# A change to a kernel

A Trainium2 kernel in raw Bass. Each change is traced through the code before it is run; then its result is given, and at the end why.

## The inputs

From the reference program:

~~~python
kernel_name = 'mk_early_fusion_d1_tok_img1024_r4_4a9458'
~~~

The reference program's inputs, by name, type and shape:

~~~text
x: float32 [64, 3, 64, 64]
txt: float32 [64, 128, 256]
L0_tok_W: float32 [256, 768]
L0_tok_b: float32 [256]
L0_tok_pos_emb: float32 [16, 256]
L0_attn_qkv_w: float32 [768, 256]
L0_attn_qkv_b: float32 [768]
L0_attn_fc_w: float32 [256, 256]
L0_attn_fc_b: float32 [256]
L0_ffn_w_ln1: float32 [256]
L0_ffn_Wq: float32 [256, 1024]
L0_ffn_Wkva: float32 [256, 64]
L0_ffn_Wkvb: float32 [32, 512]
L0_ffn_Wo: float32 [1024, 256]
L0_ffn_w_ln2: float32 [256]
L0_ffn_Wgate: float32 [256, 8]
L0_ffn_expert_bias: float32 [8]
L0_ffn_Wg: float32 [8, 256, 128]
L0_ffn_Wu: float32 [8, 256, 128]
L0_ffn_Wd: float32 [8, 128, 256]
L0_ffn_sWg: float32 [1, 256, 128]
L0_ffn_sWu: float32 [1, 256, 128]
L0_ffn_sWd: float32 [1, 128, 256]
~~~

## The kernel

This version passes the check below. Parts that the changes do not touch are left out, as marked.

~~~python
from contextlib import ExitStack
import numpy as np
import concourse.bass as bass
from concourse import mybir
F32 = mybir.dt.float32
F32R = mybir.dt.float32r
BF16 = mybir.dt.bfloat16
ALU = mybir.AluOpType
ACT = mybir.ActivationFunctionType
AX = mybir.AxisListType
P = 128
SEQS, IMG_TOK, TXT_TOK, D = 64, 16, 128, 256
T = IMG_TOK + TXT_TOK
DT = D // P
HEADS, GROUPS, HPG = 16, 4, 4
Q = 32
REM = T - P
PAD_T = P + Q
HD1 = D // HEADS
SPLIT = 6
# ... lines 21 to 25 left out
EXPERTS, ALL_E, TOPK, INNER = 8, 9, 2, 128
NEG = -1.0e30
CHUNK = 512
def need(engine, semaphore, value):
    if isinstance(value, int) and value <= 0:
        return
    engine.wait_ge(semaphore, value)
# ... lines 33 to 49 left out
def embed_phase(nc, dram, embedded, seqs):
# ... lines 51 to 53 left out
    with ExitStack() as ctx:
        sb = lambda name, shape, dt=F32: ctx.enter_context(nc.sbuf_tensor(name, shape, dt))
# ... lines 56 to 61 left out
        with nc.Block() as block:
# ... lines 63 to 82 left out
            def _(dve):
                n = width // IMG_TOK
                for c in range(chunks):
                    dve.wait_ge(sem["product"], c + 1)
                    for t in range(DT):
                        last = dve.scalar_tensor_tensor(
# ... lines 89 to 91 left out
                    last.then_inc(sem["embedded"], 1)
def attn1_phase(nc, dram, embedded, h1_scratch, seqs):
    with ExitStack() as ctx:
        sb = lambda name, shape, dt=F32: ctx.enter_context(nc.sbuf_tensor(name, shape, dt))
# ... lines 96 to 106 left out
        onehot_f = sb("a_onehot_f", [40, HEADS, P])
        onehot_rem_f = sb("a_onehot_rem_f", [41, HEADS, Q])
        onehot = sb("a_onehot", [40, HEADS, P], BF16)
        onehot_rem = sb("a_onehot_rem", [41, HEADS, Q], BF16)
# ... lines 111 to 126 left out
        stacks = [sb(f"a_stacks{i}", [SPLIT * HD1, 2 * HEADS * T + Q - REM], BF16) for i in range(2)]
        spill = [nc.dram_tensor(f"a_spill{i}", [PARTS, P, GROUPS * T], BF16).ap() for i in range(2)]
        v_main = [sb(f"a_v{i}", [P, HEADS, Q]) for i in range(2)]
        v_rem = [sb(f"a_vrem{i}", [P, GROUPS, P]) for i in range(2)]
        nmax = sb("a_nmax", [P, HEADS + GROUPS])
        nmax_parts = sb("a_nmax_parts", [P, 2, HEADS + GROUPS], BF16)
# ... lines 133 to 141 left out
        ps = ctx.enter_context(nc.psum_tensor("a_psum", [P, 8, 512], F32))
        sem = names(ctx, nc, "a", "weights const xload xs mean xc sq sqs var lnv rstd xn xnr res q qk c1 r1 c2 c3 spill0 spill1 spill2 stack "
                    "v vout vr vrout s max nm1 nm2 nmt nt st exp pv ou z lnz rz ot fc h1 store")
        EV = sem
        heads = range(HPG)
        def stacked(p, which, h, a, b):
            at = ((h % HPG * 2 + which) * GROUPS + h // HPG) * T
            return stacks[p][:, at + a:at + b]
# ... lines 150 to 163 left out
        def stack(sp, n, q):
            row, plane, src = GROUPS * T, P * GROUPS * T, spill[q]
            def write(part, made):
                if part == 0:
                    need_all(sp, (EV[made], 2 * n + 2), (EV["stack"], 16 * STACKS * (n - 1)))
# ... lines 169 to 171 left out
            def read(slot, a, b):
                dst = stacks[q][slot * HD1:(slot + 1) * HD1, 0:2 * HEADS * T].rearrange("d (j w c) -> d j w c", w=2, j=HPG)
                if a == b:
                    sp.dma_start(dst.rearrange("d j w c -> d (j w) c"),
                                 bass.AP(tensor=src.tensor, offset=src.offset + a * plane,
                                         ap=[[row, HD1], [HD1 * row, 2 * HPG], [1, row]])).then_inc(EV["stack"], 16)
                else:
                    for w, part in enumerate((a, b)):
                        sp.dma_start(dst[:, :, w, :],
                                     bass.AP(tensor=src.tensor, offset=src.offset + part * plane + w * HD1 * row,
                                             ap=[[row, HD1], [Q * row, HPG], [1, row]])).then_inc(EV["stack"], 16)
            write(0, "c1")
            write(1, "c2")
            need_all(sp, (EV["spill0"], 16 * (n + 1)), (EV["st"], GROUPS * (n - 1)))
# ... lines 186 to 227 left out
        def scores(pe, s, p, g):
            if g == 0:
                pe.wait_ge(EV["stack"], 16 * STACKS * (s + 1))
# ... lines 231 to 240 left out
            for j in heads:
                h = HPG * g + j
                mm = pe.matmul(b[Q * j:Q * j + Q, 0, 2 * T:3 * T], stacked(p, 0, h, P, PAD_T), stacked(p, 1, h, 0, T),
# ... lines 244 to 250 left out
        def scores_t(pe, s, p, g, v_read=None):
# ... lines 252 to 256 left out
            if g == 1:
                pe.wait_ge(EV["vout"], v_read)
# ... lines 259 to 265 left out
            for j in heads:
                h = HPG * g + j
                o = b[Q * j:Q * j + Q, 0, 2 * T:3 * T]
                pe.matmul(o, stacked(p, 1, h, P, PAD_T), stacked(p, 0, h, 0, T), start=True, stop=False)
                mm = pe.matmul(o, onehot_rem[:, h, :], nt[:, j, :], start=False, stop=True)
            mm.then_inc(EV["st"], 1)
        def weigh(pe, s, p, g):
# ... lines 273 to 281 left out
            for j in heads:
                mm = pe.matmul(b[Q * j:Q * j + Q], v_main[p][:, HPG * g + j, :], prob[g % 2][:, j, :],
# ... lines 284 to 292 left out
        def centre(dve, n, q):
            dve.wait_ge(EV["mean"], n + 1)
            dve.tensor_tensor(xc[:], x[q][:], spread(ps[:, 7, 0:T], 1, DT), ALU.subtract).then_inc(EV["xc"], 1)
# ... lines 296 to 305 left out
        def v_out(dve, n, q):
            dve.wait_ge(EV["v"], n + 1)
            dve.tensor_tensor(v_main[q][:, :, 0:HD1], ps[:, 4, 0:D].rearrange("p (h d) -> p h d", d=HD1),
                              bv[:].rearrange("p (h d) -> p h d", d=HD1), ALU.add).then_inc(EV["vout"], 1)
        def v_rem_out(dve, n, q):
            dve.wait_ge(EV["vr"], n + 1)
            for j in heads:
                r = slice(Q * j, Q * j + Q)
                last = dve.scalar_tensor_tensor(
                    out=v_rem[q][r, :, Q * j:Q * j + HD1],
# ... lines 316 to 319 left out
            last.then_inc(EV["vrout"], 1)
        def maxima(dve, s, g):
# ... lines 322 to 325 left out
            dve.tensor_reduce(nmax[:, HEADS + g:HEADS + g + 1], b[:, 0, 2 * T:3 * T], AX.X, ALU.max,
                              negate=True).then_inc(EV["max"], 1)
        def split_max(dve, s):
# ... lines 329 to 331 left out
            dve.tensor_tensor(nmax_parts[:, 1, :], nmax[:], nmax_parts[:, 0, :], ALU.subtract).then_inc(EV["nm2"], 1)
# ... lines 333 to 337 left out
        def sums(dve, s, g):
# ... lines 339 to 341 left out
            dve.stream_shuffle(z[:, g, :], ou[:, g, :], [HD1 + i % HD1 for i in range(Q)]).then_inc(EV["z"], 1)
        def residual(dve, s, p):
# ... lines 344 to 346 left out
            for t in range(DT):
                last = dve.scalar_tensor_tensor(out=h1[p][:, t, :], in0=ps[:, 6, t * T:(t + 1) * T],
                                                scalar=fcb[:, t:t + 1], in1=res[p][:, t, :], op0=ALU.add, op1=ALU.add)
            last.then_inc(EV["h1"], 1)
# ... lines 351 to 358 left out
        def repeat_last(act, n):
            act.wait_ge(EV["xn"], n + 1)
            act.activation(xn_rem[:].rearrange("p t (r j) -> p t r j", j=REM), spread(xn[:, :, P:T], 2, P // REM),
                           ACT.Copy).then_inc(EV["xnr"], 1)
        def first_part(act, n, which):
            act.wait_ge(EV["qk"], 2 * n + which + 1)
            need(act, EV["stack"], 16 * STACKS * n)
            act.activation(parts[0][:, which], qk[:, which], ACT.Copy).then_inc(EV["c1"], 1)
        def second_part(act, n, which):
            act.wait_ge(EV["r1"], 2 * n + which + 1)
            act.activation(parts[1][:, which], rest[:, which], ACT.Copy).then_inc(EV["c2"], 1)
        def max_rows(act, s):
            act.wait_ge(EV["nmt"], s + 1)
            act.activation(nt[0:40, :, 0:P], spread(ps[0:40, 7, 0:P], 1, HPG), ACT.Copy, scale=nt_rows[:, 0:1])
            act.activation(nt[0:40, :, P:T], ps[0:40, 7, 0:P].rearrange("p (j q) -> p j q", q=Q)[:, :, 0:REM],
                           ACT.Copy, scale=nt_rows[:, 1:2]).then_inc(EV["nt"], 1)
        def exps(act, s, g):
            act.wait_ge(EV["st"], GROUPS * s + g + 1)
# ... lines 377 to 396 left out
        def rest_one(pool, n, which):
            pool.wait_ge(EV["c1"], 2 * n + which + 1)
            pool.tensor_tensor(rest[:, which], qk[:, which], parts[0][:, which], ALU.subtract).then_inc(EV["r1"], 1)
        def third_part(pool, n, which):
            pool.wait_ge(EV["c2"], 2 * n + which + 1)
            pool.tensor_tensor(parts[2][:, which], rest[:, which], parts[1][:, which], ALU.subtract).then_inc(EV["c3"], 1)
# ... lines 403 to 416 left out
        with nc.Block() as block:
            @block.sync
            def _(sp):
# ... lines 420 to 424 left out
                stack(sp, 0, 0)
                def step(s, p, first, has_next, has_norm):
                    if has_norm:
                        load_x(sp, s + 2, p)
                    if has_next:
                        stack(sp, s + 1, 1 - p)
# ... lines 431 to 436 left out
            def _(pe):
# ... lines 438 to 447 left out
                def step(s, p, first, has_next, has_norm):
                    n, m = s + 1, s + 2
                    if has_next:
# ... lines 451 to 456 left out
                    if has_next:
                        project_v(pe, n)
                        project_v_rem(pe, n)
                    turn_max(pe, s, m if has_next else n)
# ... lines 461 to 465 left out
                    scores_t(pe, s, p, 1, m if has_next else n)
# ... lines 467 to 477 left out
            def _(dve):
# ... lines 479 to 483 left out
                for i in range(2):
                    dve.memset(stacks[i][:, 2 * HEADS * T:], 0.0)
                dve.memset(nt[Q:], 1.0)
                dve.memset(nt[0:Q], 0.0).then_inc(sem["const"], 1)
# ... lines 488 to 501 left out
                for i in range(2):
                    for j in heads:
                        r = slice(Q * j, Q * j + Q)
                        last = dve.tensor_copy(v_rem[i][r, :, Q * j + HD1:Q * j + Q],
                                               spread(spread(rem_mask[r, 0], 1, GROUPS), 2, HD1))
                last.then_inc(sem["const"], 1)
# ... lines 508 to 510 left out
                def step(s, p, first, has_next, has_norm):
# ... lines 512 to 514 left out
                    if has_next:
# ... lines 516 to 522 left out
                    if has_next:
# ... lines 524 to 539 left out
            def _(act):
# ... lines 541 to 551 left out
                def step(s, p, first, has_next, has_norm):
# ... lines 553 to 555 left out
                    if has_next:
# ... lines 557 to 574 left out
            def _(pool):
# ... lines 576 to 584 left out
                def step(s, p, first, has_next, has_norm):
# ... lines 586 to 590 left out
                    if has_next:
# ... lines 592 to 600 left out
def attn2_phase(nc, dram, h1_scratch, x2_scratch, seqs):
    with ExitStack() as ctx:
        sb = lambda name, shape, dt=F32: ctx.enter_context(nc.sbuf_tensor(name, shape, dt))
        RT = HPG + 1
# ... lines 605 to 609 left out
        wq_rope = sb("b_wq_rope", [P, DT, GROUPS, P])
        wkva = sb("b_wkva", [P, DT, P])
        w_ln = sb("b_w_ln", [P, DT])
        rope_cos = sb("b_rope_cos", [P, RT, T])
        rope_sin = sb("b_rope_sin", [P, RT, T])
        ones_avg = sb("b_ones_avg", [P, P])
        ones = sb("b_ones", [P, Q])
        eps = sb("b_eps", [P, 1])
        waited = sb("b_waited", [1, 1])
        masks_f = sb("b_masks_f", [P, 2 * P + T + REM])
        masks = sb("b_masks", [P, 2 * P + T + REM], BF16)
        mask_main, mask_main_t = masks[:, 0:P], masks[:, P:2 * P]
        mask_rem, mask_rem_t = masks[:, 2 * P:2 * P + T], masks[0:REM, 2 * P + T:]
        ident_f = sb("b_ident_f", [P, P])
        ident = sb("b_ident", [P, P], BF16)
        onehot_f = sb("b_onehot_f", [40, HEADS + GROUPS, P])
        onehot = sb("b_onehot", [40, HEADS + GROUPS, P], BF16)
        x = [sb(f"b_x{i}", [P, DT, T]) for i in range(2)]
        xs = sb("b_xs", [P, T])
        xc = sb("b_xc", [P, DT, T])
        sq = sb("b_sq", [P, DT, T])
        sqs = sb("b_sqs", [P, T])
        ln_var = sb("b_ln_var", [P, T])
        rstd = sb("b_rstd", [P, T])
        norm_a = sb("b_norm_a", [P, T])
        norm_b = sb("b_norm_b", [P, T])
        ln_rms = sb("b_ln_rms", [P, T])
        inv_rms = sb("b_inv_rms", [P, T])
# ... lines 638 to 652 stand in the diff
        nmax_parts = sb("b_nmax_parts", [P, 2, HEADS + GROUPS], BF16)
        nt = sb("b_nt", [40, P], BF16)
        prob = [sb(f"b_prob{i}", [P, HPG, P]) for i in range(2)]
        prob_q = sb("b_prob_q", [P, GROUPS, HPG, REM])
        prob_qq = sb("b_prob_qq", [REM, GROUPS, HPG, REM])
        ouz = sb("b_ouz", [P, 2, GROUPS, T])
        lnz = sb("b_lnz", [P, GROUPS, T])
        rz = sb("b_rz", [P, GROUPS, T])
        ot = sb("b_ot", [P, GROUPS, T])
# ... lines 662 to 674 stand in the diff
            token = n * T
            need_all(sp, (EV["xc"], n - 1), (EV["xload"], 16 * n))
            sp.dma_start(x[q][:], h1_scratch[:, :, bass.ds(token, T)]).then_inc(EV["xload"], 16)
        def stack(sp, n, q):
            for slot, (made, src) in enumerate((("qnh", nope[0]), ("rhi", roped_hi[q]), ("qnl", nope[1]), ("rlo", roped_lo[q]))):
                if slot == 0:
                    need_all(sp, (EV["expr_in"], n - 1), (EV["st"], GROUPS * (n - 1)), (EV[made], n + 1))
                else:
                    sp.wait_ge(EV[made], n + 1)
                for j in range(HPG):
                    sp.dma_start(stacks[q][Q * slot:Q * slot + Q, j * GROUPS * T:(j + 1) * GROUPS * T].bitcast(F32),
                                 src[Q * j:Q * j + Q, 0:GROUPS, :].rearrange("p g j -> p (g j)").bitcast(F32)).then_inc(EV["stack"], 16)
        def store_x2(sp, s, p):
            token = s * T
            need_all(sp, (EV["x2"], s + 1), (EV["store"], 16 * (s + 1)))
            sp.dma_start(x2_scratch[:, :, bass.ds(token, T)], x2[p][:]).then_inc(EV["store"], 16)
        def mean(pe, n):
            pe.wait_ge(EV["xs"], n + 1)
            need(pe, EV["nt"], n - 1)
            pe.matmul(ps[:, 6, 0:T], ones_avg[:], xs[:], start=True, stop=True).then_inc(EV["mean"], 1)
        def var(pe, n):
            pe.wait_ge(EV["sqs"], n + 1)
            pe.wait_ge(EV["xc"], n + 1)
            pe.matmul(ps[:, 6, 0:T], ones_avg[:], sqs[:], start=True, stop=True).then_inc(EV["var"], 1)
        def project_nope(pe, n):
            pe.wait_ge(EV["raw"], n + 1)
            for g in range(GROUPS):
                for k in range(DT):
                    mm = pe.matmul(ps[:, 4 + g // 2, (g % 2) * T:(g % 2 + 1) * T], wq_nope[:, k, g, :], xr[:, k, :],
                                   start=(k == 0), stop=(k == DT - 1))
            mm.then_inc(EV["qn"], 1)
        def project_rope(pe, n):
            pe.wait_ge(EV["xr"], n + 1)
            need(pe, EV["exp"], GROUPS * (n - 1))
            for g in range(RT):
                for k in range(DT):
                    w = wq_rope[:, k, g, :] if g < GROUPS else wkva[:, k, :]
                    mm = pe.matmul(ps[:, 4 + g // 3, (g % 3) * T:(g % 3 + 1) * T], w, xr[:, k, :],
                                   start=(k == 0), stop=(k == DT - 1))
            mm.then_inc(EV["qr"], 1)
        def project_v(pe, n):
            pe.wait_ge(EV["qnl"], n + 1)
            for k in range(DT):
                pe.matmul(ps[:, 4, 0:LAT], xr[:, k, 0:P], wkva[:, k, 0:LAT], start=(k == 0), stop=(k == DT - 1))
            for k in range(DT):
# ... lines 720 to 740 stand in the diff
            need(pe, EV["nb"], n_var)
            pe.matmul(ps[0:40, 6, 0:P], nmax_parts[:].rearrange("p a c -> p (a c)"), ident[:],
                      start=True, stop=True).then_inc(EV["nmt"], 1)
        def scores_t(pe, s, p, G, v_read=None):
            if G == 0:
                pe.wait_ge(EV["vout"], v_read)
            need(pe, EV["exp"], GROUPS * s + G - 1)
            b = ps[:, 4 + G % 2, :]
            q = places(p)[:, HPG * G:HPG * G + HPG, 0:P]
            pe.matmul(b, ident[:], spread(mask_main_t, 1, HPG), start=True, stop=False)
            pe.matmul(b, roped_hi[p][:, GROUPS, 0:P], q, start=False, stop=False)
            pe.matmul(b, roped_lo[p][:, GROUPS, 0:P], q, start=False, stop=False)
            if G == 0:
                pe.wait_ge(EV["nt"], s + 1)
            for m in members:
                mm = pe.matmul(b[:, m * P:(m + 1) * P], onehot[:, HPG * G + m, :], nt[:], start=False, stop=(m == HPG - 1))
            mm.then_inc(EV["st"], 1)
        def scores_t_rem(pe, s, p, n_var):
            pe.wait_ge(EV["nt"], s + 1)
            pe.wait_ge(EV["nb"], n_var)
            b, bb = ps[:, 6, 0:2 * P], ps[0:REM, 6, 2 * P:4 * P]
            q = places(p)[:, :, P:T]
            rem_max = nt[:].rearrange("r (m q) -> r m q", q=Q)[:, :, 0:REM]
            w = HPG * REM
            pe.matmul(b, roped_hi[p][:, GROUPS, 0:P], q, start=True, stop=False)
            pe.matmul(b, roped_lo[p][:, GROUPS, 0:P], q, start=False, stop=False)
            for G in range(GROUPS):
                pe.matmul(b[:, G * w:(G + 1) * w], onehot[:, HEADS + G, :], rem_max, start=False, stop=(G == GROUPS - 1))
            pe.matmul(bb, roped[p][:, GROUPS, P:T], q.bitcast(F32), start=True, stop=False)
            pe.matmul(bb, ident[0:REM, 0:REM], spread(mask_rem_t, 1, HEADS), start=False, stop=False)
            for G in range(GROUPS):
                mm = pe.matmul(bb[:, G * w:(G + 1) * w], onehot[:, HEADS + G, 0:REM], rem_max, start=False, stop=(G == GROUPS - 1))
            mm.then_inc(EV["expr_in"], 1)
        def weigh(pe, s, p, G):
            pe.wait_ge(EV["exp"], GROUPS * s + G + 1)
            for m in members:
                pe.matmul(ps[Q * m:Q * m + Q, G, 0:P], v_main[p][:], prob[G % 2][:, m, :], start=True, stop=True)
            for m in members:
                mm = pe.matmul(ps[Q * m:Q * m + Q, G, P:2 * P], ones[:], prob[G % 2][:, m, :], start=True, stop=True)
            mm.then_inc(EV["pv"], 1)
        def weigh_rem(pe, s, p):
            pe.wait_ge(EV["expr"], s + 1)
            need(pe, EV["x2"], s)
            for m in members:
                for i, (v, vr) in enumerate(((v_main[p][:], v_rem[p][:]), (ones[:], ones[0:REM, :]))):
                    o = ps[Q * m:Q * m + Q, 7, i * HPG * REM:(i + 1) * HPG * REM]
                    pe.matmul(o, v, prob_q[:, :, m, :], start=True, stop=False)
                    mm = pe.matmul(o, vr, prob_qq[:, :, m, :], start=False, stop=True)
            mm.then_inc(EV["pvr"], 1)
        def project_out(pe, s):
            pe.wait_ge(EV["ot"], s + 1)
            pe.wait_ge(EV["oz"], s + 1)
            for t in range(DT):
                for G in range(GROUPS):
                    mm = pe.matmul(ps[:, 7, t * T:(t + 1) * T], wo[:, G, t * P:(t + 1) * P], ot[:, G, :],
                                   start=(G == 0), stop=(G == GROUPS - 1))
            mm.then_inc(EV["wo"], 1)
        def centre(dve, n, q):
            dve.wait_ge(EV["mean"], n + 1)
            need(dve, EV["x1"], n)
            dve.tensor_tensor(xc[:], x[q][:], spread(ps[:, 6, 0:T], 1, DT), ALU.subtract).then_inc(EV["xc"], 1)
        def rms_terms(dve, n):
            dve.wait_ge(EV["rstd"], n + 1)
            dve.tensor_tensor(norm_a[:], rstd[:], ps[:, 6, 0:T], ALU.mult).then_inc(EV["na"], 1)
            dve.wait_ge(EV["na"], n + 1)
            dve.tensor_tensor(norm_b[:], norm_a[:], rstd[:], ALU.mult).then_inc(EV["nb"], 1)
        def rms_norm(dve, n):
            dve.wait_ge(EV["ir"], n + 1)
            dve.tensor_tensor(both[:], rstd[:], inv_rms[:], ALU.mult).then_inc(EV["both"], 1)
            dve.wait_ge(EV["both"], n + 1)
            need(dve, EV["v"], n)
            for t in range(DT):
                last = dve.scalar_tensor_tensor(out=xr[:, t, :], in0=xc[:, t, :], scalar=w_ln[:, t:t + 1], in1=both[:],
# ... lines 814 to 823 stand in the diff
            dve.memset(waited[:], 0.0)
            dve.stream_shuffle(swapped[:].rearrange("p a b -> p (a b)"), raw[:].rearrange("p a b -> p (a b)"),
                               [i ^ 1 for i in range(Q)]).then_inc(EV["swap"], 1)
            dve.wait_ge(EV["swap"], n + 1)
            dve.tensor_tensor(with_sin[:], swapped[:], rope_sin[:], ALU.mult).then_inc(EV["sin"], 1)
        def rotate(dve, n, q):
            dve.wait_ge(EV["sin"], n + 1)
            dve.wait_ge(EV["cos"], n + 1)
            dve.tensor_tensor(roped[q][:], with_sin[:], with_cos[:], ALU.add).then_inc(EV["rope"], 1)
        def v_out(dve, n, q):
            dve.wait_ge(EV["v"], n + 1)
            dve.tensor_copy(v_main[q][:], ps[:, 4, 0:LAT])
            dve.tensor_copy(v_rem[q][:], ps[0:REM, 4, LAT:2 * LAT]).then_inc(EV["vout"], 1)
        def maxima(dve, s, G):
            dve.wait_ge(EV["s"], GROUPS * s + G + 1)
            dve.tensor_reduce(nmax[:, HPG * G:HPG * G + HPG], ps[:, G % 2, :].rearrange("p (m k) -> p m k", m=HPG),
                              AX.X, ALU.max, negate=True)
            dve.tensor_reduce(nmax[:, HEADS + G:HEADS + G + 1], ps[:, 2 + G % 2, 0:T], AX.X, ALU.max,
                              negate=True).then_inc(EV["max"], 1)
        def split_max(dve, s):
            dve.wait_ge(EV["max"], GROUPS * (s + 1))
            dve.tensor_copy(nmax_parts[:, 0, :], nmax[:]).then_inc(EV["nm1"], 1)
            dve.wait_ge(EV["nm1"], s + 1)
            dve.tensor_tensor(nmax_parts[:, 1, :], nmax[:], nmax_parts[:, 0, :], ALU.subtract).then_inc(EV["nm2"], 1)
        def weighed_out(dve, s, G):
            dve.wait_ge(EV["pv"], GROUPS * s + G + 1)
            if G == 0:
                need(dve, EV["ot"], s)
            dve.tensor_copy(ouz[:, :, G, 0:P], ps[:, G, 0:2 * P].rearrange("p (a q) -> p a q", a=2)).then_inc(EV["ou"], 1)
        def weighed_rem_out(dve, s):
            dve.wait_ge(EV["pvr"], s + 1)
            w = HPG * REM
            for i in range(2):
                last = dve.tensor_copy(ouz[:, i, :, P:T], ps[:, 7, i * w:(i + 1) * w].rearrange("p (g q) -> p g q", q=REM))
            last.then_inc(EV["oz"], 1)
        def residual(dve, s, p):
            dve.wait_ge(EV["wo"], s + 1)
            need(dve, EV["store"], 16 * (s + 1))
            dve.wait_ge(EV["x1"], s + 1)
            dve.tensor_tensor(x2[p][:], ps[:, 7, 0:2 * T].rearrange("p (t j) -> p t j", t=DT), x1[p][:],
                              ALU.add).then_inc(EV["x2"], 1)
        def square(act, n):
            act.wait_ge(EV["xc"], n + 1)
            act.activation(sq[:], xc[:], ACT.Square).then_inc(EV["sq"], 1)
        def inv_std(act, n):
            act.wait_ge(EV["var"], n + 1)
            act.activation(ln_var[:], ps[:, 6, 0:T], ACT.Ln, bias=eps[:]).then_inc(EV["lnv"], 1)
            act.wait_ge(EV["lnv"], n + 1)
            act.activation(rstd[:], ln_var[:], ACT.Exp, scale=-0.5).then_inc(EV["rstd"], 1)
        def inv_mean_square(act, n):
            act.wait_ge(EV["nb"], n + 1)
            act.activation(ln_rms[:], norm_b[:], ACT.Ln, bias=eps[:]).then_inc(EV["lnr"], 1)
            act.wait_ge(EV["lnr"], n + 1)
            act.activation(inv_rms[:], ln_rms[:], ACT.Exp, scale=-0.5).then_inc(EV["ir"], 1)
        def nope_high(act, n):
# ... lines 879 to 893 stand in the diff
        def exps(act, s, G):
            act.wait_ge(EV["st"], GROUPS * s + G + 1)
            need(act, EV["pv"], GROUPS * s + G - 1)
            act.activation(prob[G % 2][:], ps[:, 4 + G % 2, :].rearrange("p (m q) -> p m q", m=HPG), ACT.Exp,
                           scale=0.125).then_inc(EV["exp"], 1)
        def exps_rem(act, s):
            act.wait_ge(EV["expr_in"], s + 1)
            act.activation(prob_q[:].rearrange("p a b q -> p (a b q)"), ps[:, 6, 0:2 * P], ACT.Exp, scale=0.125)
            act.activation(prob_qq[:].rearrange("p a b q -> p (a b q)"), ps[0:REM, 6, 2 * P:4 * P], ACT.Exp,
                           scale=0.125).then_inc(EV["expr"], 1)
        def inv_sums(act, s):
            act.wait_ge(EV["oz"], s + 1)
            act.activation(lnz[:], ouz[:, 1], ACT.Ln).then_inc(EV["lnz"], 1)
            act.wait_ge(EV["lnz"], s + 1)
            act.activation(rz[:], lnz[:], ACT.Exp, scale=-1.0).then_inc(EV["rz"], 1)
        def add_tiles(pool, n, q):
            pool.wait_ge(EV["xload"], 16 * (n + 1))
            need(pool, EV["mean"], n)
            pool.tensor_tensor(xs[:], x[q][:, 0, :], x[q][:, 1, :], ALU.add).then_inc(EV["xs"], 1)
        def add_squares(pool, n):
            pool.wait_ge(EV["sq"], n + 1)
            pool.tensor_tensor(sqs[:], sq[:, 0, :], sq[:, 1, :], ALU.add).then_inc(EV["sqs"], 1)
        def layer_norm(pool, n, q):
            pool.wait_ge(EV["rstd"], n + 1)
            need(pool, EV["x2"], n - 1)
            pool.tensor_tensor(x1[q][:], xc[:], spread(rstd[:], 1, DT), ALU.mult).then_inc(EV["x1"], 1)
        def times_cos(pool, n):
# ... lines 921 to 928 stand in the diff
                need(pool, EV["wo"], s)
            pool.tensor_tensor(ot[:], ouz[:, 0], rz[:], ALU.mult).then_inc(EV["ot"], 1)
        def each_step(engine, step):
            step(0, 0, True, True, True)
            if seqs > 4:
                with engine.Fori(0, (seqs - 4) // 2) as i:
                    step(i * 2 + 1, 1, False, True, True)
                    step(i * 2 + 2, 0, False, True, True)
            step(seqs - 3, 1, False, True, True)
            step(seqs - 2, 0, False, True, False)
            step(seqs - 1, 1, False, False, False)
        with nc.Block() as block:
            @block.sync
            def _(sp):
                for dst, name in ((wqn_t, "wqn_t"), (wkb_t, "wkb_t"), (wo_n, "wo_n"), (wq_rope, "wq_rope"), (wkva, "wkva"),
                                  (w_ln, "w_ln1"), (rope_cos, "rope_cos"), (rope_sin, "rope_sin"), (masks_f, "masks"),
                                  (ident_f, "ident"), (onehot_f, "onehot2")):
                    sp.dma_start(dst[:], dram[name]).then_inc(sem["weights"], 16)
                load_x(sp, 0, 0)
                load_x(sp, 1, 1)
                stack(sp, 0, 0)
                def step(s, p, first, has_next, has_norm):
                    if has_norm:
                        load_x(sp, s + 2, p)
                    if has_next:
                        stack(sp, s + 1, 1 - p)
                    if not first:
                        store_x2(sp, s - 1, 1 - p)
# ... lines 957 to 960 left out
            def _(pe):
                pe.wait_ge(sem["weights"], 176)
                for j in range(HPG):
                    for t in range(DT):
                        for g in range(GROUPS):
                            r = slice(Q * j, Q * j + Q)
                            pe.matmul(ps[:, j, (t * GROUPS + g) * LAT:(t * GROUPS + g + 1) * LAT],
                                      wqn_t[r, g, t * P:(t + 1) * P], wkb_t[r, g, :], start=True, stop=True)
                for j in range(HPG):
                    for g in range(GROUPS):
                        r = slice(Q * j, Q * j + Q)
                        mm = pe.matmul(ps[Q * g:Q * g + Q, 4 + j, 0:D], wkb_t[r, g, :], wo_n[r, g, :], start=True, stop=True)
# ... lines 973 to 982 left out
                def step(s, p, first, has_next, has_norm):
                    n, m = s + 1, s + 2
                    if has_next:
                        project_rope(pe, n)
                    scores(pe, s, p, 0)
                    if has_next:
                        project_nope(pe, n)
                    scores(pe, s, p, 1)
                    scores(pe, s, p, 2)
                    scores(pe, s, p, 3)
                    if has_next:
                        project_v(pe, n)
                    if not first:
                        project_out(pe, s - 1)
                    turn_max(pe, s, m if has_next else n)
                    scores_t(pe, s, p, 0, m if has_next else n)
                    if has_norm:
                        mean(pe, m)
                    scores_t(pe, s, p, 1)
                    weigh(pe, s, p, 0)
                    scores_t(pe, s, p, 2)
                    if has_norm:
                        var(pe, m)
                    weigh(pe, s, p, 1)
                    scores_t(pe, s, p, 3)
                    scores_t_rem(pe, s, p, s + 3 if has_norm else seqs)
                    weigh(pe, s, p, 2)
                    weigh(pe, s, p, 3)
                    weigh_rem(pe, s, p)
                each_step(pe, step)
                project_out(pe, seqs - 1)
            @block.vector
            def _(dve):
                dve.memset(ones_avg[:], 1.0 / D).then_inc(sem["const"], 1)
                dve.memset(ones[:], 1.0).then_inc(sem["const"], 1)
                dve.memset(eps[:], EPS)
# ... lines 1019 to 1024 stand in the diff
                dve.tensor_copy(onehot[:], onehot_f[:]).then_inc(sem["const"], 2)
                dve.wait_ge(sem["absorb"], 1)
                for j in range(HPG):
                    last = dve.tensor_copy(wq_nope[:].rearrange("p t g (j r) -> p j (t g) r", j=HPG)[:, j],
                                           ps[:, j, 0:D].rearrange("p (a r) -> p a r", r=LAT))
                last.then_inc(sem["absorbed"], 1)
                dve.tensor_copy(wo[:], ps[:, 4:8, 0:D]).then_inc(sem["absorbed"], 1)
                centre(dve, 0, 0)
                rms_terms(dve, 0)
                rms_norm(dve, 0)
                turn(dve, 0)
                rotate(dve, 0, 0)
                nope_low(dve, 0)
                v_out(dve, 0, 0)
                centre(dve, 1, 1)
                rms_terms(dve, 1)
                rms_norm(dve, 1)
                def step(s, p, first, has_next, has_norm):
                    n, m = s + 1, s + 2
                    if has_next:
                        turn(dve, n)
                    maxima(dve, s, 0)
                    if has_next:
                        rotate(dve, n, 1 - p)
                        nope_low(dve, n)
                    maxima(dve, s, 1)
                    maxima(dve, s, 2)
                    maxima(dve, s, 3)
                    split_max(dve, s)
                    if has_next:
                        v_out(dve, n, 1 - p)
                    if not first:
                        residual(dve, s - 1, 1 - p)
                    if has_norm:
                        centre(dve, m, p)
                    weighed_out(dve, s, 0)
                    if has_norm:
                        rms_terms(dve, m)
                    weighed_out(dve, s, 1)
                    if has_norm:
                        rms_norm(dve, m)
                    weighed_out(dve, s, 2)
                    weighed_out(dve, s, 3)
                    weighed_rem_out(dve, s)
                each_step(dve, step)
                residual(dve, seqs - 1, 1)
            @block.scalar
            def _(act):
                act.preload_act_table_set("natural_log_exp_and_others")
                act.wait_ge(sem["const"], 6)
                square(act, 0)
                inv_std(act, 0)
                inv_mean_square(act, 0)
                rope_raw(act, 0)
                nope_high(act, 0)
                rope_high(act, 0, 0)
                square(act, 1)
                inv_std(act, 1)
# ... lines 1083 to 1092 stand in the diff
                    exps(act, s, 0)
                    if has_norm:
                        square(act, m)
                    exps(act, s, 1)
                    if has_norm:
                        inv_std(act, m)
                    exps(act, s, 2)
                    if has_norm:
                        inv_mean_square(act, m)
                    exps(act, s, 3)
                    exps_rem(act, s)
                each_step(act, step)
                inv_sums(act, seqs - 1)
            @block.gpsimd
            def _(pool):
                add_tiles(pool, 0, 0)
                add_squares(pool, 0)
                layer_norm(pool, 0, 0)
                times_cos(pool, 0)
                rope_low(pool, 0, 0)
                add_tiles(pool, 1, 1)
                add_squares(pool, 1)
                def step(s, p, first, has_next, has_norm):
                    n, m = s + 1, s + 2
                    if not first:
                        divide(pool, s - 1)
                    if has_norm:
                        add_tiles(pool, m, p)
                    if has_next:
# ... lines 1122 to 1128 left out
def moe_phase(nc, dram, h1_scratch, x2_scratch, out_dram, tokens, width):
    chunks = tokens // width
    tiles = width // P
    with ExitStack() as ctx:
        sb = lambda name, shape, dt=F32: ctx.enter_context(nc.sbuf_tensor(name, shape, dt))
# ... lines 1134 to 1170 left out
        misc = ctx.enter_context(nc.psum_tensor("m_misc", [P, 512], F32))
# ... lines 1172 to 1234 left out
        def normalise(dve, n, q):
# ... lines 1236 to 1238 left out
            for t in range(DT):
                last = dve.scalar_tensor_tensor(out=xn[:, t, :], in0=x2[q][:, t, :], scalar=w_ln[:, t:t + 1], in1=rstd[:],
                                                op0=ALU.mult, op1=ALU.mult)
            last.then_inc(sem["xn"], 1)
        def weights_low(dve, i):
            dve.wait_ge(sem["split_hi"], i + 1)
            dve.tensor_tensor(up_parts[1][:, i], raw_up[i % 2][:], up_parts[0][:, i].bitcast(F32), ALU.subtract)
            dve.tensor_tensor(down_parts[1][:, i], raw_down[i % 2][:], down_parts[0][:, i].bitcast(F32),
                              ALU.subtract).then_inc(sem["split_lo"], 1)
        def choose(dve, n):
# ... lines 1249 to 1252 left out
            at = misc[:, 0:tiles * EXPERTS].rearrange("p (i e) -> p i e", e=EXPERTS)
            dve.tensor_tensor(logit[:], at, spread(gate_bias[:], 1, tiles), ALU.add).then_inc(route, 1)
# ... lines 1255 to 1269 left out
            dve.tensor_tensor(diff[:], top2[:], top[:], ALU.subtract).then_inc(sem["diff"], 1)
# ... lines 1271 to 1277 left out
        def shares(dve, n):
# ... lines 1279 to 1294 left out
            dve.tensor_tensor(comb_parts[:, :, 1, :], comb[:], comb_parts[:, :, 0, :].bitcast(F32), ALU.subtract).then_inc(route, 1)
# ... lines 1296 to 1306 left out
        def finish(dve, c, p):
# ... lines 1308 to 1310 left out
            for t in range(DT):
                last = dve.tensor_tensor(out[p][:, t, :], y[t][:, 0:width], both[p][:, t, :], ALU.add)
            last.then_inc(sem["out"], 1)
# ... lines 1314 to 1321 left out
        def norm_high(act, n, q):
            act.wait_ge(sem["xn"], n + 1)
            need(act, sem["gu"], ALL_E * (n - 1))
            act.activation(xn_parts[q][0][:], xn[:], ACT.Copy).then_inc(sem["xnh"], 1)
        def weights_high(act, i):
            act.wait_ge(sem[f"raw{i % 2}"], 32 * (i // 2 + 1))
            act.activation(up_parts[0][:, i], raw_up[i % 2][:], ACT.Copy)
            act.activation(down_parts[0][:, i], raw_down[i % 2][:], ACT.Copy).then_inc(sem["split_hi"], 1)
# ... lines 1330 to 1332 left out
        def share_rows(act, n, q):
            act.wait_ge(sem["combT"], n + 1)
            need(act, sem["share"], EXPERTS * (n - 1))
            act.activation(comb_rows[q][:], misc[0:2 * EXPERTS, 0:width], ACT.Copy).then_inc(sem["rows"], 1)
# ... lines 1337 to 1340 left out
        def hidden_high(act, c, p, i):
# ... lines 1342 to 1344 left out
            act.activation(hidden_parts[b][0][:], hidden[b][:], ACT.Copy).then_inc(sem["hi"], 1)
# ... lines 1346 to 1348 left out
        def norm_low(pool, n, q):
            pool.wait_ge(sem["xnh"], n + 1)
            pool.tensor_tensor(xn_parts[q][1][:], xn[:], xn_parts[q][0][:].bitcast(F32), ALU.subtract).then_inc(sem["xnl"], 1)
# ... lines 1352 to 1354 left out
        def hidden_low(pool, c, p, i):
            b = (p + i) % 2
            pool.wait_ge(sem["hi"], ALL_E * c + i + 1)
            pool.tensor_tensor(hidden_parts[b][1][:], hidden[b][:], hidden_parts[b][0][:].bitcast(F32),
                               ALU.subtract).then_inc(sem["lo"], 1)
# ... lines 1360 to 1367 left out
        with nc.Block() as block:
            @block.sync
            def _(sp):
# ... lines 1371 to 1374 left out
                for i in places:
                    need(sp, sem["split_lo"], i - 1)
                    sp.dma_start(raw_up[i % 2][:], dram["up"][:, i]).then_inc(sem[f"raw{i % 2}"], 16)
                    sp.dma_start(raw_down[i % 2][:], dram["down"][:, i]).then_inc(sem[f"raw{i % 2}"], 16)
# ... lines 1379 to 1497 left out
def host_layouts(a):
# ... lines 1499 to 1511 left out
    w = a["L0_attn_qkv_w"].T.reshape(D, HEADS, 3, HD1)
    b = a["L0_attn_qkv_b"].reshape(HEADS, 3, HD1)
# ... lines 1514 to 1517 left out
    fcw = np.zeros((HPG, Q, GROUPS, D), np.float32)
# ... lines 1519 to 1532 left out
    up = np.stack([np.concatenate([a["L0_ffn_s" + w], a["L0_ffn_" + w]]) for w in ("Wg", "Wu")])
# ... lines 1534 to 1540 left out
    cos, sin = (np.repeat(c(angle).T, 2, 0).astype(np.float32) for c in (np.cos, np.sin))
    sin[0::2] *= -1
    cos_tiles, sin_tiles = np.ones((P, HPG + 1, T), np.float32), np.zeros((P, HPG + 1, T), np.float32)
    for quadrant in range(4):
        r = slice(Q * quadrant, Q * quadrant + Q)
        cos_tiles[r, :HPG], sin_tiles[r, :HPG] = cos[:, None], sin[:, None]
        if quadrant % 2:
            cos_tiles[r, HPG], sin_tiles[r, HPG] = cos, sin
    f["rope_cos"], f["rope_sin"] = cos_tiles, sin_tiles
    one, two = np.arange(P)[:, None], np.arange(P)[None, :]
    masks = np.zeros((P, 2 * P + T + REM), np.float32)
    masks[:, 0:P][two > one] = NEG
    masks[:, P:2 * P][one > two] = NEG
    last = np.where(one % Q < REM, P + one % Q, T)
    masks[:, 2 * P:2 * P + T][np.arange(T)[None, :] > last] = NEG
    masks[:REM, 2 * P + T:][one[:REM] > two[:, :REM]] = NEG
    f["masks"] = masks
    row, place = np.arange(2 * (HEADS + GROUPS))[:, None] % (HEADS + GROUPS), np.arange(HEADS + GROUPS)[None, :]
    f["onehot2"] = np.broadcast_to((row == place).astype(np.float32)[:, :, None], (40, HEADS + GROUPS, P))
    rows = np.arange(P)
    f["rem_mask"] = (rows % Q < REM).astype(np.float32)[:, None]
    f["ident"] = np.eye(P, dtype=np.float32)
    cols = np.arange(HEADS + GROUPS)
    owns = np.zeros((HEADS + GROUPS, HEADS), np.float32)
    for h in range(HEADS):
        owns[h, h] = owns[HEADS + h // HPG, h] = 1
    f["onehot1"] = np.broadcast_to(np.concatenate([owns, owns])[:, :, None], (40, HEADS, P))
    rem = np.zeros((41, HEADS, Q), np.float32)
    rem[:40, :, :REM] = np.concatenate([owns, owns])[:, :, None]
    rem[40, :, REM:] = NEG
    f["onehot1_rem"] = rem
    main = np.concatenate([cols < HEADS] * 2)
    f["nt_rows"] = np.stack([main, ~main], 1).astype(np.float32)
    return {k: np.ascontiguousarray(v) for k, v in f.items()}
def build(nc, dram, out, seqs):
    h1 = nc.dram_tensor("h1_scratch", [P, DT, seqs * T], F32).ap()
    x2 = nc.dram_tensor("x2_scratch", [P, DT, seqs * T], F32).ap()
# ... lines 1578 to 1594 left out
~~~

## The check

Each version is built for the chip and then run in the instruction-level simulator with its race detector on. The run must end, and the outputs must be finite and agree with the reference within bounds. A version can fail by a data race, a semaphore race, a deadlock, NaN or inf, wrong values, a read of memory that it has not written, or a refusal by the build. The simulator fills memory that was never written with NaN and refuses most reads of bytes that still belong to an earlier tile.

## Change 1, to the kernel above

~~~diff
--- before.py
+++ after.py
@@ -638,15 +638,19 @@
         both = sb("b_both", [P, T])
         x1 = [sb(f"b_x1{i}", [P, DT, T]) for i in range(2)]
         xr = sb("b_xr", [P, DT, T])
+        nope_b = sb("b_nope_b", [P, GROUPS, T], BF16)
         nope = [sb(f"b_nope{i}", [P, GROUPS, T], F32R) for i in range(2)]
         raw = sb("b_raw", [P, RT, T])
         swapped = sb("b_swapped", [P, RT, T])
         with_cos = sb("b_with_cos", [P, RT, T])
         with_sin = sb("b_with_sin", [P, RT, T])
         roped = [sb(f"b_roped{i}", [P, RT, T]) for i in range(2)]
+        roped_b = [sb(f"b_roped_b{i}", [P, RT, T], BF16) for i in range(2)]
+        keys_b = [sb(f"b_keys_b{i}", [P, T], BF16) for i in range(2)]
         roped_hi = [sb(f"b_roped_hi{i}", [P, RT, T], F32R) for i in range(2)]
         roped_lo = [sb(f"b_roped_lo{i}", [P, RT, T], F32R) for i in range(2)]
         stacks = [sb(f"b_stacks{i}", [P, HEADS * T + Q - REM], F32R) for i in range(2)]
+        stack_b = sb("b_stack_b", [P, HEADS * T + Q - REM], BF16)
         v_main = [sb(f"b_v{i}", [P, LAT]) for i in range(2)]
         v_rem = [sb(f"b_vrem{i}", [REM, LAT]) for i in range(2)]
         nmax = sb("b_nmax", [P, HEADS + GROUPS])
@@ -662,13 +666,13 @@
         x2 = [sb(f"b_x2{i}", [P, DT, T]) for i in range(2)]
         ps = ctx.enter_context(nc.psum_tensor("b_psum", [P, 8, 512], F32))
         sem = names(ctx, nc, "b", "weights const absorb absorbed xload xs mean xc sq sqs var lnv rstd na nb lnr ir both x1 xr "
-                    "qn qr qnh qnl raw cos swap sin rope rhi rlo stack v vout "
+                    "qn qr qnh qnl raw cos swap sin rope rope_b rhi rlo kb stack cast nope_b v vout "
                     "s max nm1 nm2 nmt nt st exp expr_in expr pv pvr ou oz lnz rz ot wo x2 store")
         EV = sem
         members = range(HPG)
-        def place(p, G, m, a, b):
+        def place_b(G, m, a, b):
             at = (HPG * G + m) * T
-            return stacks[p][:, at + a:at + b]
+            return stack_b[:, at + a:at + b]
         def places(p):
             return stacks[p][:, 0:HEADS * T].rearrange("p (h j) -> p h j", j=T)
         def load_x(sp, n, q):
@@ -720,21 +724,25 @@
                 mm = pe.matmul(ps[0:REM, 4, LAT:2 * LAT], xr[:, k, P:T], wkva[:, k, 0:LAT], start=(k == 0), stop=(k == DT - 1))
             mm.then_inc(EV["v"], 1)
         def scores(pe, s, p, G):
+            pe.wait_ge(EV["cast"], GROUPS * s + G + 1)
             if G == 0:
-                pe.wait_ge(EV["stack"], 16 * 16 * (s + 1))
+                pe.wait_ge(EV["kb"], s + 1)
                 need(pe, EV["ou"], GROUPS * s - 1)
             elif G == 1:
                 need(pe, EV["ou"], GROUPS * s)
             else:
                 need(pe, EV["max"], GROUPS * s + G - 1)
             b, br = ps[:, G % 2, :], ps[:, 2 + G % 2, 0:T]
-            keys = roped[p][:, GROUPS, :]
+            keys = roped_b[p][:, GROUPS, :], keys_b[p][:]
             pe.matmul(b, ident[:], spread(mask_main, 1, HPG), start=True, stop=False)
             for m in members:
-                pe.matmul(b[:, m * P:(m + 1) * P], place(p, G, m, 0, P).bitcast(F32), keys[:, 0:P], start=False, stop=(m == HPG - 1))
+                for i in range(2):
+                    pe.matmul(b[:, m * P:(m + 1) * P], place_b(G, m, 0, P), keys[i][:, 0:P], start=False,
+                              stop=(m == HPG - 1 and i == 1))
             pe.matmul(br, ident[:], mask_rem, start=True, stop=False)
             for m in members:
-                mm = pe.matmul(br[Q * m:Q * m + Q], place(p, G, m, P, PAD_T).bitcast(F32), keys, start=False, stop=True)
+                for i in range(2):
+                    mm = pe.matmul(br[Q * m:Q * m + Q], place_b(G, m, P, PAD_T), keys[i], start=False, stop=(i == 1))
             mm.then_inc(EV["s"], 1)
         def turn_max(pe, s, n_var):
             pe.wait_ge(EV["nm2"], s + 1)
@@ -814,10 +822,11 @@
                                                 op0=ALU.mult, op1=ALU.mult)
             last.then_inc(EV["xr"], 1)
         def nope_low(dve, n):
-            dve.wait_ge(EV["qnh"], n + 1)
+            dve.wait_ge(EV["nope_b"], n + 1)
+            dve.tensor_copy(nope[0][:], nope_b[:]).then_inc(EV["qnh"], 1)
             for c in range(2):
                 last = dve.tensor_tensor(nope[1][:, 2 * c:2 * c + 2, :], ps[:, 4 + c, 0:2 * T].rearrange("p (g j) -> p g j", g=2),
-                                         nope[0][:, 2 * c:2 * c + 2, :].bitcast(F32), ALU.subtract)
+                                         nope_b[:, 2 * c:2 * c + 2, :], ALU.subtract)
             last.then_inc(EV["qnl"], 1)
         def turn(dve, n):
             dve.wait_ge(EV["raw"], n + 1)
@@ -879,15 +888,23 @@
             act.wait_ge(EV["qn"], n + 1)
             need(act, EV["stack"], 16 * 16 * n)
             for c in range(2):
-                last = act.activation(nope[0][:, 2 * c:2 * c + 2, :], ps[:, 4 + c, 0:2 * T].rearrange("p (g j) -> p g j", g=2), ACT.Copy)
-            last.then_inc(EV["qnh"], 1)
+                last = act.activation(nope_b[:, 2 * c:2 * c + 2, :], ps[:, 4 + c, 0:2 * T].rearrange("p (g j) -> p g j", g=2), ACT.Copy)
+            last.then_inc(EV["nope_b"], 1)
         def rope_raw(act, n):
             act.wait_ge(EV["qr"], n + 1)
             act.activation(raw[:, 0:3, :], ps[:, 4, 0:3 * T].rearrange("p (g j) -> p g j", g=3), ACT.Copy)
             act.activation(raw[:, 3:5, :], ps[:, 5, 0:2 * T].rearrange("p (g j) -> p g j", g=2), ACT.Copy).then_inc(EV["raw"], 1)
         def rope_high(act, n, q):
             act.wait_ge(EV["rope"], n + 1)
-            act.activation(roped_hi[q][:], roped[q][:], ACT.Copy).then_inc(EV["rhi"], 1)
+            act.activation(roped_b[q][:], roped[q][:], ACT.Copy).then_inc(EV["rope_b"], 1)
+            act.wait_ge(EV["rope_b"], n + 1)
+            act.activation(roped_hi[q][:], roped_b[q][:], ACT.Copy).then_inc(EV["rhi"], 1)
+        def cast(act, s, p, G):
+            if G == 0:
+                act.wait_ge(EV["stack"], 16 * 16 * (s + 1))
+                need(act, EV["s"], GROUPS * s)
+            c = slice(G * HPG * T, (G + 1) * HPG * T)
+            act.activation(stack_b[:, c], stacks[p][:, c].bitcast(F32), ACT.Copy).then_inc(EV["cast"], 1)
         def max_rows(act, s):
             act.wait_ge(EV["nmt"], s + 1)
             act.activation(nt[:], ps[0:40, 6, 0:P], ACT.Copy).then_inc(EV["nt"], 1)
@@ -921,8 +938,10 @@
             pool.wait_ge(EV["raw"], n + 1)
             pool.tensor_tensor(with_cos[:], raw[:], rope_cos[:], ALU.mult).then_inc(EV["cos"], 1)
         def rope_low(pool, n, q):
-            pool.wait_ge(EV["rhi"], n + 1)
-            pool.tensor_tensor(roped_lo[q][:], roped[q][:], roped_hi[q][:].bitcast(F32), ALU.subtract).then_inc(EV["rlo"], 1)
+            pool.wait_ge(EV["rope_b"], n + 1)
+            need(pool, EV["st"], GROUPS * (n - 1))
+            pool.tensor_tensor(roped_lo[q][:], roped[q][:], roped_b[q][:], ALU.subtract).then_inc(EV["rlo"], 1)
+            pool.tensor_tensor(keys_b[q][:], roped[q][:, GROUPS, :], roped_b[q][:, GROUPS, :], ALU.subtract).then_inc(EV["kb"], 1)
         def divide(pool, s):
             pool.wait_ge(EV["rz"], s + 1)
             if isinstance(s, int):
@@ -1019,6 +1038,7 @@
                 dve.memset(waited[:], 0.0).then_inc(sem["store"], 16)
                 for i in range(2):
                     dve.memset(stacks[i][:, HEADS * T:].bitcast(F32), 0.0)
+                dve.memset(stack_b[:, HEADS * T:], 0.0)
                 dve.wait_ge(sem["weights"], 176)
                 dve.tensor_copy(masks[:], masks_f[:]).then_inc(sem["const"], 1)
                 dve.tensor_copy(ident[:], ident_f[:]).then_inc(sem["const"], 1)
@@ -1083,10 +1103,15 @@
                 inv_mean_square(act, 1)
                 def step(s, p, first, has_next, has_norm):
                     n, m = s + 1, s + 2
+                    cast(act, s, p, 0)
+                    cast(act, s, p, 1)
                     if not first:
                         inv_sums(act, s - 1)
                     if has_next:
                         rope_raw(act, n)
+                    cast(act, s, p, 2)
+                    cast(act, s, p, 3)
+                    if has_next:
                         nope_high(act, n)
                         rope_high(act, n, 1 - p)
                     max_rows(act, s)
~~~

### Trace

1. The hunks, in order.
 - Hunk 1 adds SBUF tensors `nope_b`, `roped_b[2]`, `keys_b[2]` and one single-buffered `stack_b`, all BF16.
 - Hunk 2 adds semaphores `rope_b`, `kb`, `cast`, `nope_b`, and replaces `place(p, ...)` with `place_b`, which slices `stack_b`.
 - Hunk 3 (`scores`): the `stack` wait goes, `cast` and `kb` waits come, and each head takes two bf16 matmuls for the main read and two for the remainder read (banks 0 to 3).
 - Hunk 4 (`nope_low`): waits `nope_b`, copies it to `nope[0]`, and subtracts from PSUM banks 4 and 5.
 - Hunk 5 (ACT): `nope_high` writes `nope_b`; `rope_high` goes through `roped_b`; new `cast` writes `stack_b` per group.
 - Hunk 6 (Pool): `rope_low` waits `rope_b` and `st`, and also writes `keys_b`.
 - Hunk 7: memset of the tail of `stack_b`.
 - Hunk 8: `cast` calls placed in the ACT step.

2. Space and operands. T = 144, REM = 16, Q = 32, PAD_T = 160. Growth per partition is 4·144·2 = 1152, plus 2·5·144·2 = 2880, plus 576, plus (2304+16)·2 = 4640: 9248 bytes. The printed tensors of this phase come to roughly 115 KB, so space is not tight. The Pool subtractions use SBUF only, which respects the rule that GpSimd has no PSUM access. The PSUM operand in `nope_low` is the only one in its instruction. Both matmul operands in `scores` are bf16. No refusal appears.

3. Does the `nope_b` path order its reuse? `nope_high(n)` has `need(act, EV["stack"], 16 * 16 * n)`. With n = 1 that is 256, every DMA of `stack(0)`, and those waited on `qnh` and `qnl` at 1, so the DVE reads of `nope_b` for n = 0 are over. The DVE then waits `nope_b` at n + 1, so its copy into `nope[0]` also follows the DMA reads of `nope[0]`. The PSUM subtraction follows both ACT reads. This closes.

4. Are `roped_b` and `keys_b` rewritten under a reader? Buffer q is rewritten at n while the last readers belong to n − 2. `rope_high(n)` waits `rope`; the DVE issues `rotate(n)` after `maxima(n - 1, 0)`, which waits on `s` at 4(n−1)+1. The Tensor engine reaches that increment only after `scores(n - 2, 3)` and `scores_t_rem(n - 2)`; matmuls complete in program order by the Trainium skill's TensorE page. Pool waits on `rope_b`, so `roped_lo` and `keys_b` inherit this order. First reads: `kb` at s + 1 covers `keys_b`, and through Pool's `rope_b` wait, `roped_b`. This closes.

5. The removed `stack` wait in `scores` also protected `scores_t`, which still reads `stacks[p]` through `places(p)`. Now ACT waits `stack` at 256(s+1) in `cast(s, 0)`, and the PE waits on `cast`. At s = 0: 256, then `cast` = 1, then the PE goes on. DMA landing is ordered to the PE through ACT. `stack(s + 1)` cannot inflate the count early, since it needs `qnh`, which follows `nope_high(s + 1)` and its wait for 256(s+1). This closes.

6. Is `stack_b`, with one buffer, overwritten early? `cast(s, 0)` has `need(act, EV["s"], GROUPS * s)`; at s = 1 that is 4, all of `scores(0, ·)`; at a middle s = 5 it is 20; casts 1 to 3 follow on the same queue. The reuse from one sequence to the next closes.

7. Which columns does each group read, and which cast writes them? `cast` writes `slice(G * HPG * T, (G + 1) * HPG * T)`: G = 0 gives 0:576, G = 1 gives 576:1152, G = 2 gives 1152:1728, G = 3 gives 1728:2304. The main read `place_b(G, m, 0, P)` stays inside: m = 3, G = 0 reads 432:560. The remainder read is `place_b(G, m, P, PAD_T)`, that is at + 128 to at + 160, 32 columns for a head of 144. For m = 0 it reads 128:160, running into head 1, same group. For m = 3, G = 0, at = 432 and it reads 560:592. Columns 576:592 are written by `cast(s, 1)`, not `cast(s, 0)`.

8. Is there an order between that read and `cast(s, 1)`? The PE in `scores(s, 0)` waits `cast` at 4s + 1, `kb` and `ou`. None implies 4s + 2: `kb` at s + 1 comes from Pool, fed by `rope_b` of this sequence, which ACT incremented before the casts of step s; `ou` belongs to an earlier sequence. `cast(s, 1)` is issued directly behind `cast(s, 0)`, so the writer of 576:592 can be running while the PE goes through the bank 0 matmuls and reaches the m = 3 remainder. Nothing orders them. At s = 0, if the PE gets there first, those columns hold no data at all.

9. The other groups. G = 1, m = 3: at = 1008, read 1136:1168; 1152:1168 belongs to `cast(s, 2)`. When there is a next sequence, ACT runs `rope_raw(act, n)` before `cast(s, 2)`, and the PE runs `project_nope` after waiting `raw`, then `scores(s, 1)` on `cast` at 4s + 2. Again 4s + 3 is not required. G = 2 reads 1712:1744 and needs `cast(s, 3)`, waiting only for 4s + 3. G = 3, m = 3 reads 2288:2320; 2304:2320 is the memset tail, and 2304 + 16 = 2320 is in bounds. So three of four groups have the unordered pair in every step. The full `stack` count once covered every column at the first group; the per-group count does not cover the overlap.

10. Deadlock: `cast(s, 2)` stands behind `rope_raw(n)`, which needs `qr` from `project_rope(n)`, placed before `scores(s, 0)` on the PE; `nope_high(n)` needs `qn`, issued before `scores(s, 1)`. No cycle is seen.

11. Values: `scores` serves the maxima, and the same maxima shift numerator and sum in `scores_t`, so their coarser precision cancels; `roped_hi` plus `roped_lo` still represent the key. No wrong-value fault is found.

12. Weighing: the missing order of step 8 exists on every schedule, from the first `scores(0, 0)`. Reading never-written columns is a possible effect of the same fault at s = 0 and depends on timing. The forecast is that the race detector reports the `stack_b` read in `scores` against the next group's `cast` first.

Verdict before the run: it fails with a data race (chance of passing: 4 in 100).

### Result

The version failed with a data race.

~~~text
RaceCondition: Single-core race (core 0)
READ(b_stack_b) without proper synchronization with prior op WRITE(b_stack_b) which is Activation instruction #1298, but this READ is only synchronized with Activation instructions through #1297.
Prior Instruction I-4523 : ACT Activation out=[dt.bfloat16@b_stack_b_set+576:[[2320, 128], [1, 576]]] in=[dt.float32@b_stacks0_set+576:[[2320, 128], [1, 576]], 0, 1, 0] func=ActivationFunctionType.Copy  update:S[b_cast]++1
Current Instruction I-2728 :  PE Matmult out=[dt.float32@b_psum_set+394240:[[4096, 32], [1, 144]]] in=[dt.bfloat16@b_roped_b0_set+576:[[720, 128], [1, 144]], dt.bfloat16@b_stack_b_set+560:[[2320, 128], [1, 32]]] start_tensor_calc=False stop_tensor_calc=False tile_size=(128, 32) tile_position=(0, 96) 
~~~

## Trying a fix

Step 8 found this, and step 9 its repeats in groups 1 and 2. The matmul reads `b_stack_b` columns 560:592, tile position 96, so m = 3 of group 0; Activation #1298 writes from 576. The PE is synchronised only through #1297. Each group but the last must wait for one more `cast`.

~~~diff
--- before.py
+++ after.py
@@ -725,5 +725,5 @@
             mm.then_inc(EV["v"], 1)
         def scores(pe, s, p, G):
-            pe.wait_ge(EV["cast"], GROUPS * s + G + 1)
+            pe.wait_ge(EV["cast"], GROUPS * s + min(G + 2, GROUPS))
             if G == 0:
                 pe.wait_ge(EV["kb"], s + 1)
~~~

The waits become 4s + 2, 4s + 3, 4s + 4 and 4s + 4, which cover the 16 columns each group borrows from the next. The new risk is a deadlock: `cast(s, 2)` stands behind `inv_sums(s - 1)` and `rope_raw(n)`, but their inputs come from the previous step and from `project_rope(n)`, issued before `scores(s, 0)`. No cycle appears. A value error or a race hidden by this one remains possible but looks unlikely. Chance of passing: 89 in 100.

The patched version passed the check.

The pass confirms that the raised counts close the reported race, and no deadlock or wrong value follows; the patched version was not run on a chip. The patch is a cure, with a little more order than the data needs: groups 0 to 2 wait for all 576 columns of the next `cast` though each reads 16 of them. That gives up the overlap of those matmuls with the next group's `cast`. Groups 1 and 2 were not tested apart.

## Why change 1 failed

The rule that decides is the message's: a read needs its writer's completion. The Trainium skill's overview says the same of engines, which meet only through semaphores. A count that covers a group's own chunk says nothing of the chunk behind it.

In the passing kernel the same `P, PAD_T` overlap read `stacks[p]`, after `16 * 16 * (s + 1)` covered every column that the copies write; the tail from 2304 on is memset.

Harm on a chip is unclear. The shared columns feed pad rows, which `[:, :, 0:REM]` drops if finite; never-written NaN bytes at s = 0 could spread through the `ident` matmul of `turn_max` (not run).

The trace in hindsight. The forecast was right. Steps 7 and 8 decided it, and both hold.

Recounted: 9248 bytes of growth; 256 per stack; reads 560:592, 1136:1168, 1712:1744 and 2288:2320.

Step 2's total is partial, since some allocations are left out; the patched version adds none and fits. Step 9's same fault for G = 1 and G = 2 is not in the message; the patched version orders those reads too. Its pass also settles the open doubts of steps 10 and 11, deadlock and precision, under this check. The never-written read at s = 0 remains not run.

To carry over. When one full wait is replaced by a count per chunk, compare each reader's column range with the chunk's written range, padding included: a padded slice of the last head can reach into the next chunk.
